# A change to a kernel

A Trainium2 kernel in raw Bass. Each change is traced through the code before it is run; then its result is given, and at the end why.

## The inputs

The reference program's inputs, by name, type and shape:

~~~text
L0_attn_x: float32 [2, 1024, 256]
L0_attn_W_kv_down: float32 [256, 64]
L0_attn_W_k_nope: float32 [64, 512]
L0_attn_W_k_rope: float32 [64, 256]
L0_attn_W_v: float32 [64, 512]
L0_attn_W_q_down: float32 [256, 192]
L0_attn_W_q_nope: float32 [192, 2048]
L0_attn_W_q_rope: float32 [192, 1024]
L0_attn_W_o: float32 [2048, 256]
L0_ffn_w1: float32 [1024, 256]
L0_ffn_b1: float32 [1024]
L0_ffn_w2: float32 [256, 1024]
L0_ffn_b2: float32 [256]
~~~

## The kernel

This version passes the check below. Parts that the changes do not touch are left out, as marked.

~~~python
from contextlib import ExitStack
import concourse.bass as bass
from concourse import mybir
P = 128
B, T, D = 2, 1024, 256
H, HKV = 16, 4
ROPE, NOPE, VD = 64, 128, 128
LAT, QR = 64, 192
INNER = 1024
LN_EPS, Q_EPS, QMAX = 1e-5, 1e-8, 127.0
SCALE = float(ROPE + NOPE) ** -0.5
MAGIC = 12582912.0
MASKED = -1e30
LOWEST = -3e38
N = B * T
NT = T // P
TT = N // P
REP = H // HKV
STEPS = B * REP
CH = 512
VC = LAT + 1
F32, F32R, F16, BF16, U32 = (mybir.dt.float32, mybir.dt.float32r, mybir.dt.float16, mybir.dt.bfloat16,
                             mybir.dt.uint32)
ALU, ACT, AX = mybir.AluOpType, mybir.ActivationFunctionType, mybir.AxisListType
def score_chunks():
    chunks = []
    for j in range(NT):
        q, left = j * P, T - j * P
        while left:
            w = left if left <= CH else (CH if left - CH >= 2 * P else left - 2 * P)
            chunks.append((j, q - P, 2 * P, P) if w == P else (j, q, w, w))
            q, left = q + w, left - w
    return chunks
KEY_BANKS = ((0, 1), (2, 5))
WVO_BANKS = (0, 1, 2, 5)
FT_BANKS = (0, 1, 2, 5, 6)
CHUNKS = score_chunks()
NC = len(CHUNKS)
ENDS = [max(c for c, x in enumerate(CHUNKS) if x[0] == j) + 1 for j in range(NT)]
SBANKS, PFRING, PRING = 3, 4, 4
assert NC % SBANKS == 0 and NC % PFRING == 0 and NT % PRING == 0
MAX_UNITS = [[(7, 0)], [(6, 0)], [(5, 0)], [(4, 0)], [(3, 0), (2, CH)], [(1, 0), (0, CH)]]
NU = len(MAX_UNITS)
USES = NU + 1
MAX_SLOT = {0: (1, 2), 1: (1, 3), 2: (1, 4), 3: (1, 5), 5: (1, 6), 6: (2, 0), 7: (2, 1)}
assert [u for _, u in sorted((m * -NT + slot, u) for slot, (m, u) in MAX_SLOT.items())] == list(range(USES))
QHI_SLOT = 4
MISC = [
# ... lines 49 to 53 left out
MISC_TURN = B * sum(len(m) for m in MISC)
MISC_BASE = 6
def misc_index(s, kind, k):
    n = sum(len(MISC[t % REP]) for t in range(s))
    return n + [x[1:] for x in MISC[s % REP]].index((kind, k))
def build(nc, x, w_kv_down, w_k_nope, w_k_rope, w_v, w_q_down, w_q_nope, w_q_rope, w_o, w1, b1, w2, b2,
          cos_rows, sin_rows, out):
    with ExitStack() as ctx:
        def sb(name, shape, dt, where=ctx):
            return where.enter_context(nc.sbuf_tensor(name, shape, dt))
        def sem(name):
            return ctx.enter_context(nc.semaphore(name))
        wq_dram = nc.dram_tensor("wq_split", [H, P, 4 * P], F32).ap()
        kr_dram = nc.dram_tensor("k_rotated", [B, HKV, ROPE, 2, T], F32).ap()
        acc = sb("acc", [P, TT, D], F32)
# ... lines 69 to 89 left out
        sm = {}
# ... lines 91 to 100 left out
        def ps(name, shape):
            return ctx.enter_context(nc.psum_tensor(name, shape, F32))
# ... lines 103 to 131 left out
        w1_sb, w2_sb = (w[:, :, :, :].bitcast(F32).rearrange("p h k m -> p (h k m)").rearrange("p (t n) -> p t n", t=t)
                        for w, t in zip(w_split, (INNER // P, D // P)))
        w1q = wqr_a[:, :, :].rearrange("p h r -> p (h r)").bitcast(BF16).rearrange("p (t d) -> p t d", d=D)
        w2q = wqr_r[:, :, :].rearrange("p h r -> p (h r)").bitcast(BF16).rearrange("p (t d) -> p t d", d=INNER)
# ... lines 136 to 172 left out
        S = {n: sem(n) for n in names}
# ... lines 174 to 183 left out
        NPART = 4
        PT = TT // NPART
        def q_of(m):
            return (m % STEPS) // REP, m % REP
        @block.sync
        def _(sp):
            def load_x(t):
                sp.dma_start(acc[:, t * PT:(t + 1) * PT, :], x_tok[:, t * PT:(t + 1) * PT, :]).then_inc(x_parts[t], 16)
            def load_wqn(g):
                c = slice(g * REP * NOPE, (g + 1) * REP * NOPE)
                sp.dma_start(wqn_a[g % 2][:, :], w_q_nope[0:P, c]).then_inc(wqn_in[g % 2], 16)
                sp.dma_start(wqn_r[g % 2][:, :], w_q_nope[P:QR, c]).then_inc(wqn_in[g % 2], 16)
# ... lines 196 to 210 left out
            for g in range(HKV):
# ... lines 212 to 215 left out
                sp.wait_ge(S["wqr_lo"], 2 * (g + 1))
                sp.wait_ge(S["wqk_hi"], 3 * (g + 1))
                sp.wait_ge(S["wqk_lo"], 3 * (g + 1))
                sp.dma_start(wq_dram[g * REP:(g + 1) * REP].rearrange("h p (k m) -> p h k m", k=4),
                             w_split[g % 2][:, :, :, :].bitcast(F32)).then_inc(wq_stored[g % 2], 16)
            sp.wait_ge(S["down_psum"], 2 * NPART)
            sp.wait_ge(S["wkr_split"], 3)
            sp.wait_ge(S["wqk_psum"], HKV)
            sp.wait_ge(wq_stored[0], 16 * 2)
            for r in range(REP):
                sp.dma_start(wq[r][:, :, :].bitcast(F32), wq_dram[r].rearrange("p (k m) -> p k m", k=4)).then_inc(wq_in[r], 16)
            sp.dma_start(w1_sb, w1.rearrange("(p t) n -> p t n", p=P)).then_inc(S["w12_in"], 16)
            sp.wait_ge(wq_stored[1], 16 * 2)
            sp.dma_start(w2_sb, w2.rearrange("(t p) n -> p t n", p=P)).then_inc(S["w12_in"], 16)
            def store_keys(n):
                gp, t = n // 4, n % 4
                b, cb = t // 2, slice(t % 2 * CH, (t % 2 + 1) * CH)
                sp.wait_ge(S["kr_hi"], n + 1)
                sp.wait_ge(S["kr_lo"], n + 1)
                sp.dma_start(kr_dram[b, 2 * gp:2 * gp + 2, :, :, cb].rearrange("g r k t -> (g r) k t"),
                             k_split[n % 2][:, :, :].bitcast(F32)).then_inc(kr_stored[n % 2], 16)
            for b in range(B):
                for n in range(2 * b, 2 * b + 2):
                    store_keys(n)
# ... lines 240 to 243 left out
            sp.wait_ge(S["xq_done"], 1)
            sp.wait_ge(S["xt_psum"], 2 * NPART)
            sp.dma_start(acc[:, :, :], x_tok).then_inc(S["acc_in"], 16)
            for n in range(4, 8):
                store_keys(n)
# ... lines 249 to 251 left out
            def row_of_maxima(n, s):
                sp.wait_ge(S["m_cast_done"], n + 1)
                for k in range(2):
                    sp.dma_start(m_row[s % 2][k:k + 1, :], m_cast[:, k, :]).then_inc(S["m_row_in"], 16)
# ... lines 256 to 288 left out
        def _(pool):
# ... lines 290 to 305 left out
            def weight_low(g):
                hs, ws = slice(g * REP, (g + 1) * REP), w_split[g % 2]
                pool.wait_ge(S["wqr_hi"], 2 * (g + 1))
                for k, w in enumerate((wqr_a, wqr_r)):
                    pool.tensor_tensor(ws[:, :, 2 * k + 1, 0:ROPE], w[:, hs, :], ws[:, :, 2 * k, 0:ROPE], ALU.subtract)\
                        .then_inc(S["wqr_lo"], 1)
            for t in range(NPART):
                c = slice(PT * t, PT * t + PT)
                pool.wait_ge(S["var_done"], t + 1)
                pool.tensor_tensor(sm["rstd"][:, c], sm["var_eps"][:, c], sm["half"], ALU.pow).then_inc(S["rstd_done"], 1)
                if t == 2:
                    weight_low(0)
            for g in range(1, HKV):
                weight_low(g)
            pool.wait_ge(S["xmax_done"], 1)
            pool.partition_all_reduce(sm["xall"], sm["xrow"], P, bass.bass_isa.ReduceOp.max).then_inc(S["xall_done"], 1)
            for n in range(4):
                pool.wait_ge(S["kr_ab"], 2 * n + 2)
                pool.tensor_tensor(kt_a[n % 2][:, :], kt_a[n % 2][:, :], kt_b[:, :], ALU.add).then_inc(S["kr_sum"], 1)
                pool.wait_ge(S["kr_hi"], n + 1)
                pool.tensor_tensor(k_split[n % 2][:, 1, :], kt_a[n % 2][:, :], k_split[n % 2][:, 0, :], ALU.subtract)\
                    .then_inc(S["kr_lo"], 1)
            pool.wait_ge(S["kr_lo"], 4)
            HR = ROPE // 2
            def rotate(n, s, used):
                raw = q_raw[s % 2]
                pool.wait_ge(S["misc_used"], used)
                pool.tensor_tensor(q_swap[0:HR, :], raw[HR:ROPE, :], sin_sb[HR:ROPE, :], ALU.mult)\
                    .then_inc(S["pool_step"], 1)
                pool.wait_ge(S["pool_step"], 4 * n - 3)
                pool.tensor_tensor(q_swap[HR:ROPE, :], raw[0:HR, :], sin_sb[0:HR, :], ALU.mult)\
                    .then_inc(S["pool_step"], 1)
                pool.wait_ge(S["pool_step"], 4 * n - 2)
                pool.tensor_tensor(raw[0:ROPE, :], raw[0:ROPE, :], cos_sb[0:ROPE, :], ALU.mult)\
                    .then_inc(S["pool_step"], 1)
                pool.wait_ge(S["pool_step"], 4 * n - 1)
                pool.tensor_tensor(raw[0:ROPE, :], raw[0:ROPE, :], q_swap[:, :], ALU.add).then_inc(S["pool_step"], 1)
                pool.wait_ge(S["pool_step"], 4 * n)
                pool.sem_inc(S["rotated"], 1)
            def query_low(n, s):
                pool.wait_ge(S["qhi_done"], n + 1)
                pool.tensor_tensor(q_lo[s % 2][:, :], q_raw[s % 2][:, :], q_hi[s % 4][:, :], ALU.subtract)\
                    .then_inc(S["qlo_done"], 1)
                pool.wait_ge(S["qlo_done"], n + 1)
            pool.wait_ge(S["rotated"], 1)
            rotate(1, 1, 4)
            query_low(0, 0)
            query_low(1, 1)
            rotate(2, 2, 6)
            pool.sem_inc(S["prep_pool"], 1)
            for s in ("prep_pe", "prep_act", "prep_dve", "prep_sp"):
                pool.wait_ge(S[s], 1)
            pool.memset(o_norm[:, :, :], 0.0).then_inc(S["fill_o"], 1)
            pool.memset(o_hi[0][:, :].bitcast(F32), 0.0).then_inc(S["fill_o"], 1)
            pool.memset(o_lo[0][:, :].bitcast(F32), 0.0).then_inc(S["fill_o"], 1)
            pool.wait_ge(S["fill_o"], 3)
            with pool.Fori(0, HKV) as g:
                for s in range(STEPS):
# ... lines 364 to 369 left out
            pool.wait_ge(S["f_hrow"], 1)
            pool.partition_all_reduce(sm["hall"], sm["hrow"], P, bass.bass_isa.ReduceOp.max).then_inc(S["f_hall"], 1)
        @block.scalar
        def _(act):
# ... lines 374 to 380 left out
            def xt(t):
                for k in range(2):
                    act.wait_ge(S["xt_psum"], 2 * t + k + 1)
                    if t >= 2:
                        act.wait_ge(S["down_psum"], 2 * (t - 1))
                    act.activation(xt_hi[t % 2][:, k, :], bank[2 * (t % 2) + k], ACT.Copy)\
                       .then_inc(S["xt_hi_done"], 1)
            def down(t):
                b, c, cb = t // 2, slice(t * CH, (t + 1) * CH), slice(t % 2 * CH, (t % 2 + 1) * CH)
                ranks, rest = bank[2 * (t % 2)], bank[2 * (t % 2) + 1]
                act.wait_ge(S["down_psum"], 2 * t + 1)
                act.activation(qc_hi[:, c], ranks, ACT.Copy).then_inc(S["down_hi"], 1)
                act.wait_ge(S["down_psum"], 2 * t + 2)
                act.activation(qc_rest[0:LAT, c], rest[0:LAT, :], ACT.Copy).then_inc(S["down_hi"], 1)
                act.activation(k_hi[b][LAT:P, cb], rest[LAT:P, :], ACT.Copy).then_inc(S["down_hi"], 1)
                act.activation(kv_f[LAT:P, c], rest[LAT:P, :], ACT.Copy).then_inc(S["down_hi"], 1)
            def weight_turned(g):
                if g:
                    act.wait_ge(S["wqk_psum"], g)
                for k in range(2):
                    act.wait_ge(S["wqt_psum"], 2 * g + k + 1)
                    act.activation(wqn_t[:, 2 * k:2 * k + 2, :],
                                   bank[4 + k][:, 0:2 * QR].rearrange("p (h q) -> p h q", q=QR), ACT.Copy)\
                       .then_inc(S["wqt_copied"], 1)
# ... lines 405 to 422 left out
            for t in range(NPART):
# ... lines 424 to 429 left out
                if t + 2 < NPART:
                    xt(t + 2)
            def keys_high(n):
                act.wait_ge(S["kr_sum"], n + 1)
                if n >= 2:
                    act.wait_ge(kr_stored[n % 2], 16 * (n // 2))
                act.activation(k_split[n % 2][:, 0, :], kt_a[n % 2][:, :], ACT.Copy).then_inc(S["kr_hi"], 1)
            def query(n, s, idx, k):
                act.wait_ge(S["misc_full"], idx + 1)
                if k == 0 and n is not None:
                    act.wait_ge(S["qlo_done"], n - 1)
                act.activation(q_raw[s % 2][:, k * CH:(k + 1) * CH], misc[:, :], ACT.Copy).then_inc(S["misc_used"], 1)
            def query_high(n, s):
                act.wait_ge(S["rotated"], n + 1)
                act.activation(q_hi[s % 4][:, :], q_raw[s % 2][:, :], ACT.Copy).then_inc(S["qhi_done"], 1)
            def both_chunks(m):
                for k in range(2):
                    query(m if m == 2 else None, m, 2 * m + k, k)
            def turned_integers(i):
                act.wait_ge(S["ft_psum"], i + 1)
                src = bank[FT_BANKS[i % len(FT_BANKS)]].bitcast(BF16)
                if i < 4:
                    dst = qx_t[:, i // 2, (i % 2) * T:(i % 2 + 1) * T]
                elif i < 6:
                    dst = w1_t[:, i - 4, :]
                else:
                    dst, src = w2_t[:, 4 * (i - 6):4 * (i - 5), :], src.rearrange("p (t n) -> p t n", n=D)
                act.activation(dst, src, ACT.Copy).then_inc(S["ft_copied"], 1)
            def weight_integers(k, w, q, name, tiles):
                act.wait_ge(S["w_scaled"], 1)
                for t in range(tiles):
                    ins = act.activation(w[:, t, :], w[:, t, :], ACT.Copy, scale=sm["rw1s" if k == 0 else "rw2s"][:, t:t + 1],
                                         bias=MAGIC)
                ins.then_inc(S["w_rounded"], 1)
                act.wait_ge(S["wqr_lo"], 2 * HKV)
                act.wait_ge(S["w_rounded"], k + 1)
                act.activation(q, w, ACT.Copy, bias=-MAGIC).then_inc(S[name], 1)
            keys_high(0)
            keys_high(1)
            both_chunks(0)
            keys_high(2)
            keys_high(3)
            both_chunks(1)
            query_high(0, 0)
            for k in range(2):
                act.wait_ge(S["kvt_psum"], k + 1)
                act.activation(kv_tok[:, 8 * k:8 * k + 8, 0:LAT], bank[5 + k].rearrange("p (t l) -> p t l", l=LAT),
                               ACT.Copy).then_inc(S["kvt_hi"], 1)
            act.wait_ge(S["x_rounded"], 1)
            act.activation(xq, acc[:, :, :], ACT.Copy, bias=-MAGIC).then_inc(S["xq_done"], 1)
            keys_high(4)
            weight_integers(0, w1_sb, w1q, "w1q_done", INNER // P)
            for n in range(5, 8):
                keys_high(n)
            query_high(1, 1)
            for k in range(4):
                act.wait_ge(S["wvo_psum"], k + 1)
                act.activation(wvo_hi[:, 2 + 2 * k:4 + 2 * k, :], bank[WVO_BANKS[k]].rearrange("p (h n) -> p h n", n=D),
                               ACT.Copy, scale=sm["kpow"]).then_inc(S["wvo_hi_done"], 1)
            both_chunks(2)
            weight_integers(1, w2_sb, w2q, "w2q_done", D // P)
            for i in range(8):
                turned_integers(i)
            act.wait_ge(S["ft_copied"], 8)
            act.sem_inc(S["prep_act"], 1)
            act.sem_inc(S["exp_done"], SBANKS)
            for s in ("prep_pe", "prep_dve", "prep_pool", "prep_sp"):
                act.wait_ge(S[s], 1)
            def turn_high(pair, k, idx):
                act.wait_ge(S["misc_full"], idx + 1)
                act.activation(o_hi[pair][:, k * CH:(k + 1) * CH], misc[:, :], ACT.Copy).then_inc(S["o_hi_done"], 1)
# ... lines 501 to 546 left out
        def _(dve):
            step = [0]
            def chained(ins):
                step[0] += 1
                ins.then_inc(S["dve_step"], 1)
                dve.wait_ge(S["dve_step"], step[0])
            mv = sm["mean_var"].rearrange("p (t k) -> p t k", k=2)
            def statistics(t):
                dve.wait_ge(x_parts[t], 16)
                for i in range(PT):
                    ins = dve.bn_stats(bnst[:, i, :], acc[:, PT * t + i, :])
                chained(ins)
                for i in range(PT):
                    ins = dve.bn_aggr(mv[:, PT * t + i, :], bnst[:, i, :])
                chained(ins)
                dve.tensor_scalar(sm["var_eps"][:, PT * t:PT * t + PT], mv[:, PT * t:PT * t + PT, 1], LN_EPS, None,
                                  ALU.add).then_inc(S["var_done"], 1)
            def layernorm(t):
                dve.wait_ge(S["rstd_done"], t + 1)
                for i in range(PT):
                    k = PT * t + i
                    ins = dve.tensor_scalar(acc[:, k, :], acc[:, k, :], mv[:, k, 0:1], sm["rstd"][:, k:k + 1],
                                            ALU.subtract, ALU.mult)
                ins.then_inc(S["xn_done"], 1)
            def swapped_key_weights():
                dve.wait_ge(S["wkr_in"], 16)
                halves = wkr[LAT:P, 0:2, :].rearrange("p k (g a r) -> p k g a r", g=HKV, a=2)
                for a in range(2):
                    ins = dve.tensor_scalar(halves[:, 1, :, a, :], halves[:, 0, :, 1 - a, :], -1.0, None, ALU.mult)
                    if a == 0:
                        chained(ins)
                ins.then_inc(S["wkr_split"], 1)
            def xt_low(t):
                for k in range(2):
                    dve.wait_ge(S["xt_hi_done"], 2 * t + k + 1)
                    dve.tensor_tensor(xt_lo[t % 2][:, k, :], bank[2 * (t % 2) + k], xt_hi[t % 2][:, k, :], ALU.subtract)\
                       .then_inc(S["xt_lo_done"], 1)
            def down_low(t):
                b, c, cb = t // 2, slice(t * CH, (t + 1) * CH), slice(t % 2 * CH, (t % 2 + 1) * CH)
                ranks, rest = bank[2 * (t % 2)], bank[2 * (t % 2) + 1]
                dve.wait_ge(S["down_hi"], 4 * t + 1)
                dve.tensor_tensor(qc_lo[:, c], ranks, qc_hi[:, c], ALU.subtract).then_inc(S["down_lo"], 1)
                dve.wait_ge(S["down_hi"], 4 * t + 4)
                dve.tensor_tensor(qc_rest[LAT:P, c], rest[0:LAT, :], qc_rest[0:LAT, c], ALU.subtract)\
                   .then_inc(S["down_lo"], 1)
                dve.tensor_tensor(k_lo[b][LAT:P, cb], rest[LAT:P, :], k_hi[b][LAT:P, cb], ALU.subtract)\
                   .then_inc(S["down_lo"], 1)
            def weight_low(g):
                ws = w_split[g % 2]
                dve.wait_ge(S["wqk_hi"], 3 * (g + 1))
                pk = bank[6].rearrange("p (k h l) -> p k h l", k=2, l=LAT)
                dve.tensor_tensor(ws[:, :, 1, ROPE:P], pk[:, 0], ws[:, :, 0, ROPE:P], ALU.subtract)\
                   .then_inc(S["wqk_lo"], 1)
                for o in (0, LAT):
                    dve.tensor_tensor(ws[o:o + LAT, :, 3, ROPE:P], pk[0:LAT, 1], ws[o:o + LAT, :, 2, ROPE:P],
                                      ALU.subtract).then_inc(S["wqk_lo"], 1)
# ... lines 603 to 607 left out
            def largest(t):
                dve.wait_ge(S["xn_done"], t + 1)
                dve.tensor_reduce(sm["xmax"][:, t:t + 1], acc[:, PT * t:PT * t + PT, :].rearrange("p t d -> p (t d)"),
                                  AX.X, ALU.max, apply_absolute_value=True).then_inc(S["xpart_done"], 1)
            layernorm(1)
            xt_low(0)
# ... lines 614 to 633 left out
            largest(3)
            dve.wait_ge(S["xpart_done"], NPART)
            dve.tensor_reduce(sm["xrow"], sm["xmax"], AX.X, ALU.max).then_inc(S["xmax_done"], 1)
            down_low(3)
            weight_low(3)
            def keys_products(n):
                cb = slice(n % 2 * CH, (n % 2 + 1) * CH)
                dve.wait_ge(S["kr_psum"], n + 1)
                if n >= 2:
                    dve.wait_ge(S["kr_lo"], n - 1)
                dve.tensor_tensor(kt_a[n % 2][:, :], bank[KEY_BANKS[n % 2][0]], cos_sb[:, cb], ALU.mult).then_inc(S["kr_ab"], 1)
                if n >= 1:
                    dve.wait_ge(S["kr_sum"], n)
                dve.tensor_tensor(kt_b[:, :], bank[KEY_BANKS[n % 2][1]], sin_sb[:, cb], ALU.mult).then_inc(S["kr_ab"], 1)
            def latent_powers():
                chained(dve.tensor_reduce(sm["kmax"][LAT:P, 0:1], kv_f[LAT:P, :], AX.X, ALU.max, apply_absolute_value=True))
                chained(dve.tensor_scalar(sm["kmax"][LAT:P, 1:2], sm["kmax"][LAT:P, 0:1], 1e-30, None, ALU.max))
                chained(dve.tensor_single_scalar(sm["kpow"][LAT:P, :].bitcast(U32), sm["kmax"][LAT:P, 1:2].bitcast(U32),
                                                 0x7F800000, ALU.bitwise_and))
                chained(dve.tensor_copy(sm["kpow"][0:LAT, :], sm["kpow"][LAT:P, :]))
                chained(dve.reciprocal(sm["rkpow"][LAT:P, :], sm["kpow"][LAT:P, :]))
                dve.tensor_scalar(kv_f[LAT:P, :], kv_f[LAT:P, :], sm["rkpow"][LAT:P, :], None, ALU.mult)\
                   .then_inc(S["kv_pow"], 1)
            mcol = sm["mcol"].rearrange("p (k i) -> p k i", k=2)
            def maxima(n, s, u):
                dve.wait_ge(S["max_done"], USES * n + (u + 1))
                dve.memset(sm["tick"], 0.0)
                for i, o in MAX_UNITS[u]:
                    w = (i + 1) * P
                    ins = dve.tensor_tensor_reduce(junk[:, o:o + w], pmax[:, o:o + w], cmask[:, T - w:T], 1.0, LOWEST,
                                                   ALU.add, ALU.max, mcol[:, s % 2, i:i + 1])
                ins.then_inc(S["max_read"], 1)
            def cast_maxima(n):
                dve.wait_ge(S["max_done"], USES * n + USES)
                dve.wait_ge(S["m_row_in"], 32 * n)
                dve.tensor_scalar(m_cast[:, 0, :], pmax[0:NT, 0:P], -1.0, None, ALU.mult).then_inc(S["m_split"], 1)
                dve.wait_ge(S["m_split"], n + 1)
                dve.scalar_tensor_tensor(out=m_cast[:, 1, :], in0=pmax[0:NT, 0:P], scalar=-1.0, in1=m_cast[:, 0, :],
                                         op0=ALU.mult, op1=ALU.subtract).then_inc(S["m_cast_done"], 1)
                dve.wait_ge(S["m_cast_done"], n + 1)
                dve.sem_inc(S["max_read"], 1)
            def pmax_use(n, s, u):
                if u < NU:
                    maxima(n, s, u)
                else:
                    cast_maxima(n)
            def normalise(n2, pv, half, odd, turned):
                hb = head[half][:, 0:4 * VC].rearrange("p (t c) -> p t c", c=VC)
                rc = sm["recip"][:, 4 * half:4 * half + 4]
                dve.wait_ge(S["pv_done"], pv)
                dve.reciprocal(rc, hb[:, :, LAT]).then_inc(S["norm_step"], 1)
                dve.wait_ge(S["norm_step"], n2)
                if turned is not None:
                    dve.wait_ge(S["misc_full"], turned)
                dve.tensor_tensor(o_norm[:, 4 * half:4 * half + 4, LAT * odd:LAT * odd + LAT], hb[:, :, 0:LAT],
                                  rc.unsqueeze(2).broadcast_to([P, 4, LAT]), ALU.mult).then_inc(S["head_read"], 1)
            def turn_low(pair, k, nth):
                dve.wait_ge(S["o_hi_done"], nth)
                c = slice(k * CH, (k + 1) * CH)
                dve.tensor_tensor(o_lo[pair][:, c], misc[:, :], o_hi[pair][:, c], ALU.subtract).then_inc(S["misc_used"], 1)
            def add_out(b, k, idx):
                dve.wait_ge(S["misc_full"], idx + 1)
                a = acc[:, NT * b + 2 * k:NT * b + 2 * k + 2, :]
                dve.tensor_tensor(a, misc[:, :].rearrange("p (t n) -> p t n", n=D), a, ALU.add).then_inc(S["misc_used"], 1)
            dve.wait_ge(S["tab_in"], 32)
            keys_products(0)
            keys_products(1)
            latent_powers()
            keys_products(2)
            keys_products(3)
            dve.wait_ge(S["xall_done"], 1)
            chained(dve.tensor_scalar(sm["sx"], sm["xall"], 1.0 / QMAX, Q_EPS, ALU.mult, ALU.max))
            chained(dve.reciprocal(sm["rsx"], sm["sx"]))
            xf = acc[:, :, :].rearrange("p t d -> p (t d)")
            dve.wait_ge(S["xt_psum"], 2 * NPART)
            dve.tensor_scalar(xf, xf, sm["rsx"], MAGIC, ALU.mult, ALU.add).then_inc(S["x_rounded"], 1)
            HR = ROPE // 2
            dve.wait_ge(S["misc_used"], 2)
            raw = q_raw[0]
            dve.tensor_tensor(q_swap[0:HR, :], raw[HR:ROPE, :], sin_sb[HR:ROPE, :], ALU.mult)
            chained(dve.tensor_tensor(q_swap[HR:ROPE, :], raw[0:HR, :], sin_sb[0:HR, :], ALU.mult))
            chained(dve.tensor_tensor(raw[0:ROPE, :], raw[0:ROPE, :], cos_sb[0:ROPE, :], ALU.mult))
            dve.tensor_tensor(raw[0:ROPE, :], raw[0:ROPE, :], q_swap[:, :], ALU.add).then_inc(S["rotated"], 1)
            for k in range(2):
                dve.wait_ge(S["kvt_hi"], k + 1)
                dve.tensor_tensor(kv_tok[:, 8 * k:8 * k + 8, VC:VC + LAT], bank[5 + k].rearrange("p (t l) -> p t l", l=LAT),
                                  kv_tok[:, 8 * k:8 * k + 8, 0:LAT], ALU.subtract).then_inc(S["kvt_lo"], 1)
            dve.wait_ge(S["w12_in"], 32)
            dve.tensor_reduce(sm["w1s"], w1_sb, AX.X, ALU.max, apply_absolute_value=True)
            chained(dve.tensor_reduce(sm["w2s"], w2_sb, AX.X, ALU.max, apply_absolute_value=True))
            for w in ("w1s", "w2s"):
                ins = dve.tensor_scalar(sm[w], sm[w], 1.0 / QMAX, Q_EPS, ALU.mult, ALU.max)
            chained(ins)
            dve.tensor_scalar(sm["s1"], sm["w1s"], sm["sx"], None, ALU.mult)
            for w in ("w1s", "w2s"):
                ins = dve.reciprocal(sm["r" + w], sm[w])
            chained(ins)
            dve.sem_inc(S["w_scaled"], 1)
            for n in range(4, 9):
                if n < 8:
                    keys_products(n)
                    dve.wait_ge(S["kr_ab"], 2 * n + 2)
                    dve.tensor_tensor(kt_a[n % 2][:, :], kt_a[n % 2][:, :], kt_b[:, :], ALU.add).then_inc(S["kr_sum"], 1)
                pmax_use(0, 0, n - 4)
                if n > 4:
                    m = n - 1
                    dve.wait_ge(S["kr_hi"], m + 1)
                    dve.tensor_tensor(k_split[m % 2][:, 1, :], kt_a[m % 2][:, :], k_split[m % 2][:, 0, :], ALU.subtract)\
                       .then_inc(S["kr_lo"], 1)
            for k in range(4):
                dve.wait_ge(S["wvo_hi_done"], k + 1)
                dve.scalar_tensor_tensor(out=wvo_lo[:, 2 + 2 * k:4 + 2 * k, :],
                                         in0=bank[WVO_BANKS[k]].rearrange("p (h n) -> p h n", n=D),
                                         scalar=sm["kpow"], in1=wvo_hi[:, 2 + 2 * k:4 + 2 * k, :],
                                         op0=ALU.mult, op1=ALU.subtract).then_inc(S["wvo_lo_done"], 1)
                pmax_use((5 + k) // USES, (5 + k) // USES, (5 + k) % USES)
            dve.wait_ge(S["acc_in"], 16)
            dve.sem_inc(S["prep_dve"], 1)
            dve.sem_inc(S["head_read"], 1)
            dve.sem_inc(S["lo_done"], PFRING)
            for s in ("prep_pe", "prep_act", "prep_pool", "prep_sp"):
                dve.wait_ge(S[s], 1)
            for i in (2, 3):
                dve.memset(p_hi[i][:, 0:2 * P], 1.0).then_inc(S["fill_p"], 1)
                dve.memset(p_lo[i][:, 0:2 * P], 0.0).then_inc(S["fill_p"], 1)
# ... lines 759 to 798 left out
            for k in range(2):
                dve.tensor_scalar(dg[:, k, :], identf[:, :], sm["w2s"][:, k:k + 1], None, ALU.mult).then_inc(S["f_dg"], 1)
            for i in range(32):
                t, c = i // 8, i % 8
# ... lines 803 to 806 left out
            dve.wait_ge(S["f_max"], 1)
            dve.tensor_reduce(sm["hrow"], sm["hmax"], AX.X, ALU.max).then_inc(S["f_hrow"], 1)
            dve.wait_ge(S["b2_in"], 32)
            for t in range(TT // 2):
                a = acc[:, 2 * t:2 * t + 2, :]
                dve.tensor_tensor(a, a, b2_row[:, :, :], ALU.add).then_inc(S["f_step"], 1)
            dve.wait_ge(S["f_hall"], 1)
            dve.tensor_scalar(sm["sh"], sm["hall"], 1.0 / QMAX, Q_EPS, ALU.mult, ALU.max).then_inc(S["f_step"], 1)
            dve.wait_ge(S["f_step"], TT // 2 + 1)
            dve.reciprocal(sm["rsh"], sm["sh"]).then_inc(S["f_step"], 1)
            dve.wait_ge(S["f_step"], TT // 2 + 2)
            dve.wait_ge(S["f_dgps"], 1)
            for k in range(2):
                dve.tensor_scalar(s2_row[:, k, :], bank[7][:, 0:D], sm["sh"], None, ALU.mult).then_inc(S["f_s2"], 1)
            for t in range(4):
                for hf in range(2):
                    h = hid[:, 4 * hf:4 * hf + 4, t * CH:(t + 1) * CH]
                    dve.tensor_scalar(h, h, sm["rsh"], MAGIC, ALU.mult, ALU.add).then_inc(S["f_round"], 1)
            def result(u):
                dve.wait_ge(S["f_out"], u + 1)
                if u >= 2:
                    dve.wait_ge(stored[u % 2], 16 * (u // 2))
                y = res[u % 2]
                dve.tensor_tensor(y[:, :, :], bank[u % 4].rearrange("p (t n) -> p t n", n=D), s2_row[:, :, :], ALU.mult)\
                   .then_inc(S["f_mul"], 1)
                dve.wait_ge(S["f_mul"], u + 1)
                dve.tensor_tensor(y[:, :, :], y[:, :, :], acc[:, 2 * u:2 * u + 2, :], ALU.add).then_inc(S["f_res"], 1)
            dve.wait_ge(S["f_s2"], 2)
            for u in range(TT // 2):
                result(u)
        @block.tensor
        def _(pe):
            def mm(dst, lhs, rhs, start, stop, last=None):
                ins = pe.matmul(dst, lhs, rhs, start=start, stop=stop, skip_group_check=True)
                if last is not None:
                    ins.then_inc(last, 1)
                return ins
            def split3(dst, lhs, rhs, last):
                n = len(lhs)
                for k in range(n):
                    (lh, ll), (rh, rl) = lhs[k], rhs[k]
                    mm(dst, lh, rh, k == 0, False)
                    mm(dst, lh, rl, False, False)
                    ins = mm(dst, ll, rh, False, k == n - 1)
                if last is not None:
                    ins.then_inc(last, 1)
            def turn_xn(t):
                pe.wait_ge(S["xn_done"], t + 1)
                if t >= 2:
                    pe.wait_ge(S["down_hi"], 4 * (t - 1))
                    pe.wait_ge(S["down_lo"], 3 * (t - 1))
                for k in range(2):
                    for i in range(PT):
                        ins = pe.transpose(bank[2 * (t % 2) + k][:, i * P:(i + 1) * P],
                                           acc[:, PT * t + i, k * P:(k + 1) * P], identf[:, :])
                    ins.then_inc(S["xt_psum"], 1)
            def down(t):
                pe.wait_ge(S["xt_lo_done"], 2 * t + 2)
                for m in range(2):
                    ms = slice(m * P, (m + 1) * P)
                    split3(bank[2 * (t % 2) + m], [(wd_hi[:, k, ms], wd_lo[:, k, ms]) for k in range(2)],
                           [(xt_hi[t % 2][:, k, :], xt_lo[t % 2][:, k, :]) for k in range(2)], S["down_psum"])
            def turn_weights(g):
                pe.wait_ge(wqn_in[g % 2], 32 * (g // 2 + 1))
                if g:
                    pe.wait_ge(S["wqt_copied"], 2 * g)
                for k in range(2):
                    o = bank[4 + k]
                    for hh in range(2):
                        cols = slice((2 * k + hh) * NOPE, (2 * k + hh + 1) * NOPE)
                        pe.transpose(o[:, hh * QR:hh * QR + P], wqn_a[g % 2][:, cols], identf[:, :])
                        ins = pe.transpose(o[:, hh * QR + P:(hh + 1) * QR], wqn_r[g % 2][:, cols],
                                           identf[0:QR - P, 0:QR - P])
                    ins.then_inc(S["wqt_psum"], 1)
            def join_weights(g):
                pe.wait_ge(S["wt_copied"], 1)
                pe.wait_ge(S["wqt_copied"], 2 * g + 2)
                if g:
                    pe.wait_ge(S["wqk_lo"], 3 * g)
                o = bank[6]
                for hh in range(REP):
                    mm(o[:, hh * LAT:(hh + 1) * LAT], wqn_t[:, hh, 0:P], wkv_t[:, g, :], True, True)
                    ins = mm(o[0:LAT, (REP + hh) * LAT:(REP + hh + 1) * LAT], wqn_t[:, hh, P:QR], wkv_t[:, g, :], True, True)
                ins.then_inc(S["wqk_psum"], 1)
# ... lines 891 to 908 left out
            def keys(n):
                gp, t = n // 4, n % 4
                b, cb = t // 2, slice(t % 2 * CH, (t % 2 + 1) * CH)
                if n < 2:
                    pe.wait_ge(S["down_lo"], 3 * (NPART - 1 + n))
                    pe.wait_ge(S["down_hi"], 4 * (NPART - 1 + n))
                else:
                    pe.wait_ge(S["kr_ab"], 2 * (n - 2) + 2)
                for k in range(2):
                    ms = slice(gp * P, (gp + 1) * P)
                    split3(bank[KEY_BANKS[n % 2][k]], [(wkr_hi[LAT:P, k, ms], wkr_lo[LAT:P, k, ms])],
                           [(k_hi[b][LAT:P, cb], k_lo[b][LAT:P, cb])], S["kr_psum"] if k else None)
            def query(b, r, k, idx):
                pe.wait_ge(S["misc_used"], idx)
                w = wq[r]
                c = slice(b * T + k * CH, b * T + (k + 1) * CH)
                mm(misc[:, :], w[:, 0, :], qc_hi[:, c], True, False)
                mm(misc[:, :], w[:, 0, :], qc_lo[:, c], False, False)
                mm(misc[:, :], w[:, 1, :], qc_hi[:, c], False, False)
                mm(misc[:, :], w[:, 2, :], qc_rest[:, c], False, False)
                mm(misc[:, :], w[:, 3, :], qc_rest[:, c], False, True, S["misc_full"])
            def first_queries(m):
                pe.wait_ge(wq_in[m], 16)
                for k in range(2):
                    query(0, m, k, 2 * m + k)
            def max_unit(n, s, u):
                b = (s % STEPS) // REP
                pe.wait_ge(S["max_read"], USES * n + u)
                for i, o in MAX_UNITS[u]:
                    w = max((i + 1) * P, 2 * P)
                    for c in range(0, w, CH):
                        cw = min(CH, w - c)
                        if w - c > CH and w - c - CH < 2 * P:
                            cw = CH
                        ins = mm(pmax[:, o + c:o + c + cw], q_hi[s % 4][:, i * P:(i + 1) * P], k_hi[b][:, c:c + cw],
                                 True, True)
                ins.then_inc(S["max_done"], 1)
            def pmax_use(n, s, u):
                if u < NU:
                    max_unit(n, s, u)
                else:
                    pe.wait_ge(S["max_read"], USES * n + NU)
                    pe.transpose(pmax[0:NT, 0:P], sm["mcol"][:, NT * (s % 2):NT * (s % 2 + 1)], identf[:, :])\
                      .then_inc(S["max_done"], 1)
# ... lines 953 to 980 left out
            def turn_pair(k, idx, read):
                pe.wait_ge(S["head_read"], read)
                pe.wait_ge(S["misc_used"], idx)
                for i in range(4):
                    ins = pe.transpose(misc[:, i * P:(i + 1) * P], o_norm[:, 4 * k + i, :], identf[:, :])
                ins.then_inc(S["misc_full"], 1)
            def out_tiles(k, entry, idx):
                pe.wait_ge(S["misc_used"], idx)
                for i in range(2):
                    ts_ = slice((2 * k + i) * P, (2 * k + i + 1) * P)
                    o = misc[:, i * D:(i + 1) * D]
                    for p in range(2):
                        hi = wvo_hi[:, bass.ds(entry + p, 1), :].rearrange("p a n -> p (a n)")
                        lo = wvo_lo[:, bass.ds(entry + p, 1), :].rearrange("p a n -> p (a n)")
                        mm(o, o_hi[p][:, ts_], hi, p == 0, False)
                        mm(o, o_hi[p][:, ts_], lo, False, False)
                        ins = mm(o, o_lo[p][:, ts_], hi, False, p == 1)
                ins.then_inc(S["misc_full"], 1)
            keys(0)
            keys(1)
            first_queries(0)
            keys(2)
            keys(3)
            first_queries(1)
            pe.wait_ge(S["kv_pow"], 1)
            pe.wait_ge(S["kr_ab"], 8)
            pe.wait_ge(S["wqk_lo"], 3 * HKV)
            for k in range(2):
                for i in range(8):
                    t = 8 * k + i
                    ins = pe.transpose(bank[5 + k][:, i * LAT:(i + 1) * LAT], kv_f[LAT:P, t * P:(t + 1) * P],
                                       identf[LAT:P, LAT:P])
                ins.then_inc(S["kvt_psum"], 1)
            for n in range(4, 8):
                if n == 5:
                    pe.wait_ge(S["kvt_lo"], 2)
                keys(n)
                if n == 4:
                    pe.wait_ge(S["qhi_done"], 1)
                    pe.wait_ge(kr_in[0], 32)
                pmax_use(0, 0, n - 4)
            pmax_use(0, 0, 4)
            pe.wait_ge(S["wo_in"], 16)
            pe.wait_ge(S["kr_ab"], 16)
            for k in range(4):
                for i in range(4):
                    h = 4 * k + i
                    row = LAT * (h % 2)
                    ins = mm(bank[WVO_BANKS[k]][row:row + LAT, (i // 2) * D:(i // 2 + 1) * D], wkv_t[:, HKV + h // REP, :],
                             wo_sb[:, h, :], True, True)
                ins.then_inc(S["wvo_psum"], 1)
                if 5 + k == USES:
                    pe.wait_ge(S["qhi_done"], 2)
                pmax_use((5 + k) // USES, (5 + k) // USES, (5 + k) % USES)
            first_queries(2)
            def turn_integers(i, tiles):
                if i >= len(FT_BANKS):
                    pe.wait_ge(S["ft_copied"], i - len(FT_BANKS) + 1)
                o = bank[FT_BANKS[i % len(FT_BANKS)]].bitcast(BF16)
                for k, tile in enumerate(tiles):
                    ins = pe.transpose(o[:, k * P:(k + 1) * P], tile, ident[:, :])
                ins.then_inc(S["ft_psum"], 1)
            pe.wait_ge(S["wvo_lo_done"], 4)
            pe.wait_ge(S["xq_done"], 1)
            for k in range(4):
                turn_integers(k, [xq[:, (k % 2) * 8 + i, (k // 2) * P:(k // 2 + 1) * P] for i in range(8)])
            pe.wait_ge(S["w1q_done"], 1)
            for k in range(2):
                turn_integers(4 + k, [w1q[:, i, k * P:(k + 1) * P] for i in range(8)])
            pe.wait_ge(S["w2q_done"], 1)
            for k in range(2):
                turn_integers(6 + k, [w2q[:, i % 2, 4 * k + i // 2::INNER // P] for i in range(8)])
# ... lines 1053 to 1130 left out
_INS = ["L0_attn_x", "L0_attn_W_kv_down", "L0_attn_W_k_nope", "L0_attn_W_k_rope", "L0_attn_W_v", "L0_attn_W_q_down",
        "L0_attn_W_q_nope", "L0_attn_W_q_rope", "L0_attn_W_o", "L0_ffn_w1", "L0_ffn_b1", "L0_ffn_w2", "L0_ffn_b2"]
def rotation_tables():
    import numpy as np
    theta = (np.float32(1.0) / np.power(np.float32(10000.0), np.arange(0, ROPE, 2, dtype=np.float32) / np.float32(ROPE))
             ).astype(np.float32)
    ang = np.outer(theta, np.arange(T, dtype=np.float32)).astype(np.float32)
    cos, sin = np.cos(ang.astype(np.float64)), np.sin(ang.astype(np.float64))
    return (np.concatenate([cos] * 4).astype(np.float32),
            np.concatenate([sin, -sin] * 2).astype(np.float32))
def kernel(**inputs):
# ... lines 1142 to 1146 left out
    for name in _INS:
        a = np.ascontiguousarray(inputs[name])
        arrays[f"in_{name}"] = a
        args.append(nc.dram_tensor(f"in_{name}", a.shape, mybir.dt.from_np(a.dtype), kind="ExternalInput").ap())
    for name, a in zip(("cos", "sin"), rotation_tables()):
        arrays[f"in_{name}"] = a
        args.append(nc.dram_tensor(f"in_{name}", a.shape, F32, kind="ExternalInput").ap())
    out = nc.dram_tensor("out_x", (B, T, D), F32, kind="ExternalOutput").ap()
# ... lines 1155 to 1158 left out
~~~

## The check

Each version is built for the chip and then run in the instruction-level simulator with its race detector on. The run must end, and the outputs must be finite and agree with the reference within bounds. A version can fail by a data race, a semaphore race, a deadlock, NaN or inf, wrong values, a read of memory that it has not written, or a refusal by the build. The simulator fills memory that was never written with NaN and refuses most reads of bytes that still belong to an earlier tile.

## Change 1, to the kernel above

~~~diff
--- before.py
+++ after.py
@@ -222,11 +222,14 @@
             sp.wait_ge(S["wkr_split"], 3)
             sp.wait_ge(S["wqk_psum"], HKV)
             sp.wait_ge(wq_stored[0], 16 * 2)
-            for r in range(REP):
+            def load_wq(r):
                 sp.dma_start(wq[r][:, :, :].bitcast(F32), wq_dram[r].rearrange("p (k m) -> p k m", k=4)).then_inc(wq_in[r], 16)
+            load_wq(0)
             sp.dma_start(w1_sb, w1.rearrange("(p t) n -> p t n", p=P)).then_inc(S["w12_in"], 16)
             sp.wait_ge(wq_stored[1], 16 * 2)
             sp.dma_start(w2_sb, w2.rearrange("(t p) n -> p t n", p=P)).then_inc(S["w12_in"], 16)
+            for r in range(1, REP):
+                load_wq(r)
             def store_keys(n):
                 gp, t = n // 4, n % 4
                 b, cb = t // 2, slice(t % 2 * CH, (t % 2 + 1) * CH)
@@ -319,13 +322,15 @@
                 weight_low(g)
             pool.wait_ge(S["xmax_done"], 1)
             pool.partition_all_reduce(sm["xall"], sm["xrow"], P, bass.bass_isa.ReduceOp.max).then_inc(S["xall_done"], 1)
-            for n in range(4):
+            def keys_sum(n):
                 pool.wait_ge(S["kr_ab"], 2 * n + 2)
                 pool.tensor_tensor(kt_a[n % 2][:, :], kt_a[n % 2][:, :], kt_b[:, :], ALU.add).then_inc(S["kr_sum"], 1)
                 pool.wait_ge(S["kr_hi"], n + 1)
                 pool.tensor_tensor(k_split[n % 2][:, 1, :], kt_a[n % 2][:, :], k_split[n % 2][:, 0, :], ALU.subtract)\
                     .then_inc(S["kr_lo"], 1)
-            pool.wait_ge(S["kr_lo"], 4)
+                pool.wait_ge(S["kr_lo"], n + 1)
+            keys_sum(0)
+            keys_sum(1)
             HR = ROPE // 2
             def rotate(n, s, used):
                 raw = q_raw[s % 2]
@@ -351,6 +356,8 @@
             rotate(1, 1, 4)
             query_low(0, 0)
             query_low(1, 1)
+            keys_sum(2)
+            keys_sum(3)
             rotate(2, 2, 6)
             pool.sem_inc(S["prep_pool"], 1)
             for s in ("prep_pe", "prep_act", "prep_dve", "prep_sp"):
@@ -467,27 +474,28 @@
             keys_high(0)
             keys_high(1)
             both_chunks(0)
-            keys_high(2)
-            keys_high(3)
-            both_chunks(1)
-            query_high(0, 0)
             for k in range(2):
                 act.wait_ge(S["kvt_psum"], k + 1)
                 act.activation(kv_tok[:, 8 * k:8 * k + 8, 0:LAT], bank[5 + k].rearrange("p (t l) -> p t l", l=LAT),
                                ACT.Copy).then_inc(S["kvt_hi"], 1)
+            both_chunks(1)
+            query_high(0, 0)
+            weight_integers(0, w1_sb, w1q, "w1q_done", INNER // P)
+            keys_high(2)
+            keys_high(3)
             act.wait_ge(S["x_rounded"], 1)
             act.activation(xq, acc[:, :, :], ACT.Copy, bias=-MAGIC).then_inc(S["xq_done"], 1)
             keys_high(4)
-            weight_integers(0, w1_sb, w1q, "w1q_done", INNER // P)
-            for n in range(5, 8):
-                keys_high(n)
             query_high(1, 1)
+            keys_high(5)
+            weight_integers(1, w2_sb, w2q, "w2q_done", D // P)
+            keys_high(6)
+            keys_high(7)
             for k in range(4):
                 act.wait_ge(S["wvo_psum"], k + 1)
                 act.activation(wvo_hi[:, 2 + 2 * k:4 + 2 * k, :], bank[WVO_BANKS[k]].rearrange("p (h n) -> p h n", n=D),
                                ACT.Copy, scale=sm["kpow"]).then_inc(S["wvo_hi_done"], 1)
             both_chunks(2)
-            weight_integers(1, w2_sb, w2q, "w2q_done", D // P)
             for i in range(8):
                 turned_integers(i)
             act.wait_ge(S["ft_copied"], 8)
@@ -699,14 +707,16 @@
             keys_products(0)
             keys_products(1)
             latent_powers()
-            keys_products(2)
-            keys_products(3)
-            dve.wait_ge(S["xall_done"], 1)
-            chained(dve.tensor_scalar(sm["sx"], sm["xall"], 1.0 / QMAX, Q_EPS, ALU.mult, ALU.max))
-            chained(dve.reciprocal(sm["rsx"], sm["sx"]))
-            xf = acc[:, :, :].rearrange("p t d -> p (t d)")
-            dve.wait_ge(S["xt_psum"], 2 * NPART)
-            dve.tensor_scalar(xf, xf, sm["rsx"], MAGIC, ALU.mult, ALU.add).then_inc(S["x_rounded"], 1)
+            dve.wait_ge(S["w12_in"], 32)
+            dve.tensor_reduce(sm["w1s"], w1_sb, AX.X, ALU.max, apply_absolute_value=True)
+            chained(dve.tensor_reduce(sm["w2s"], w2_sb, AX.X, ALU.max, apply_absolute_value=True))
+            for w in ("w1s", "w2s"):
+                ins = dve.tensor_scalar(sm[w], sm[w], 1.0 / QMAX, Q_EPS, ALU.mult, ALU.max)
+            chained(ins)
+            for w in ("w1s", "w2s"):
+                ins = dve.reciprocal(sm["r" + w], sm[w])
+            chained(ins)
+            dve.sem_inc(S["w_scaled"], 1)
             HR = ROPE // 2
             dve.wait_ge(S["misc_used"], 2)
             raw = q_raw[0]
@@ -718,23 +728,20 @@
                 dve.wait_ge(S["kvt_hi"], k + 1)
                 dve.tensor_tensor(kv_tok[:, 8 * k:8 * k + 8, VC:VC + LAT], bank[5 + k].rearrange("p (t l) -> p t l", l=LAT),
                                   kv_tok[:, 8 * k:8 * k + 8, 0:LAT], ALU.subtract).then_inc(S["kvt_lo"], 1)
-            dve.wait_ge(S["w12_in"], 32)
-            dve.tensor_reduce(sm["w1s"], w1_sb, AX.X, ALU.max, apply_absolute_value=True)
-            chained(dve.tensor_reduce(sm["w2s"], w2_sb, AX.X, ALU.max, apply_absolute_value=True))
-            for w in ("w1s", "w2s"):
-                ins = dve.tensor_scalar(sm[w], sm[w], 1.0 / QMAX, Q_EPS, ALU.mult, ALU.max)
-            chained(ins)
+            dve.wait_ge(S["xall_done"], 1)
+            chained(dve.tensor_scalar(sm["sx"], sm["xall"], 1.0 / QMAX, Q_EPS, ALU.mult, ALU.max))
             dve.tensor_scalar(sm["s1"], sm["w1s"], sm["sx"], None, ALU.mult)
-            for w in ("w1s", "w2s"):
-                ins = dve.reciprocal(sm["r" + w], sm[w])
-            chained(ins)
-            dve.sem_inc(S["w_scaled"], 1)
-            for n in range(4, 9):
+            chained(dve.reciprocal(sm["rsx"], sm["sx"]))
+            xf = acc[:, :, :].rearrange("p t d -> p (t d)")
+            dve.wait_ge(S["xt_psum"], 2 * NPART)
+            dve.tensor_scalar(xf, xf, sm["rsx"], MAGIC, ALU.mult, ALU.add).then_inc(S["x_rounded"], 1)
+            for n in range(2, 9):
                 if n < 8:
                     keys_products(n)
+                if 4 <= n < 8:
                     dve.wait_ge(S["kr_ab"], 2 * n + 2)
                     dve.tensor_tensor(kt_a[n % 2][:, :], kt_a[n % 2][:, :], kt_b[:, :], ALU.add).then_inc(S["kr_sum"], 1)
-                pmax_use(0, 0, n - 4)
+                pmax_use(0, 0, n - 2)
                 if n > 4:
                     m = n - 1
                     dve.wait_ge(S["kr_hi"], m + 1)
@@ -746,7 +753,8 @@
                                          in0=bank[WVO_BANKS[k]].rearrange("p (h n) -> p h n", n=D),
                                          scalar=sm["kpow"], in1=wvo_hi[:, 2 + 2 * k:4 + 2 * k, :],
                                          op0=ALU.mult, op1=ALU.subtract).then_inc(S["wvo_lo_done"], 1)
-                pmax_use((5 + k) // USES, (5 + k) // USES, (5 + k) % USES)
+                if k < 2:
+                    pmax_use(1, 1, k)
             dve.wait_ge(S["acc_in"], 16)
             dve.sem_inc(S["prep_dve"], 1)
             dve.sem_inc(S["head_read"], 1)
@@ -999,11 +1007,8 @@
             keys(0)
             keys(1)
             first_queries(0)
-            keys(2)
-            keys(3)
-            first_queries(1)
             pe.wait_ge(S["kv_pow"], 1)
-            pe.wait_ge(S["kr_ab"], 8)
+            pe.wait_ge(S["kr_ab"], 4)
             pe.wait_ge(S["wqk_lo"], 3 * HKV)
             for k in range(2):
                 for i in range(8):
@@ -1011,15 +1016,16 @@
                     ins = pe.transpose(bank[5 + k][:, i * LAT:(i + 1) * LAT], kv_f[LAT:P, t * P:(t + 1) * P],
                                        identf[LAT:P, LAT:P])
                 ins.then_inc(S["kvt_psum"], 1)
-            for n in range(4, 8):
-                if n == 5:
+            first_queries(1)
+            for n in range(2, 9):
+                if n == 3:
                     pe.wait_ge(S["kvt_lo"], 2)
-                keys(n)
-                if n == 4:
+                if n < 8:
+                    keys(n)
+                if n == 2:
                     pe.wait_ge(S["qhi_done"], 1)
                     pe.wait_ge(kr_in[0], 32)
-                pmax_use(0, 0, n - 4)
-            pmax_use(0, 0, 4)
+                pmax_use(0, 0, n - 2)
             pe.wait_ge(S["wo_in"], 16)
             pe.wait_ge(S["kr_ab"], 16)
             for k in range(4):
@@ -1029,9 +1035,10 @@
                     ins = mm(bank[WVO_BANKS[k]][row:row + LAT, (i // 2) * D:(i // 2 + 1) * D], wkv_t[:, HKV + h // REP, :],
                              wo_sb[:, h, :], True, True)
                 ins.then_inc(S["wvo_psum"], 1)
-                if 5 + k == USES:
+                if k == 0:
                     pe.wait_ge(S["qhi_done"], 2)
-                pmax_use((5 + k) // USES, (5 + k) // USES, (5 + k) % USES)
+                if k < 2:
+                    pmax_use(1, 1, k)
             first_queries(2)
             def turn_integers(i, tiles):
                 if i >= len(FT_BANKS):
~~~

### Trace

1. The diff, in its order.
 - SP: `load_wq(0)` stays ahead of the w1 load, and `load_wq(1..3)` move behind the w2 load. Touches `wq[r]`, `wq_in[r]`, `w_split` under `w1_sb`/`w2_sb`, `w12_in`.
 - Pool: the loop over n = 0..3 becomes `keys_sum(n)`, with a wait on `kr_lo` in each call. `keys_sum(0)` and `(1)` run first; `(2)` and `(3)` come after `query_low(1, 1)`.
 - ACT: `kvt_hi` copies move before `both_chunks(1)`, `weight_integers(0)` before `keys_high(2)`, `query_high(1, 1)` between `keys_high(4)` and `keys_high(5)`, and `weight_integers(1)` before `keys_high(6)`.
 - DVE: weight scales move behind `latent_powers()`. The x scale and rounding move behind `kvt_lo`. The loop becomes n = 2..8 with `pmax_use(0, 0, n - 2)`.
 - DVE, wvo loop: `pmax_use(1, 1, k)` for k < 2.
 - PE: `keys(2)`, `keys(3)` enter a loop n = 2..8, the kvt transposes come before `first_queries(1)`, and the wait on `kr_ab` drops from 8 to 4. The wait on `qhi_done` 2 moves to k == 0, with `pmax_use(1, 1, k)` for k < 2.

2. SP. Does a load of `wq[1]` now overtake its data? It reads `wq_dram[1]`, part of the g = 0 store, and `sp.wait_ge(wq_stored[0], 16 * 2)` still precedes all loads. w1 goes into `w_split[0]` after that wait, and w2 into `w_split[1]` after `wq_stored[1]` reaches 32. SP waits on nothing of the new key order up to there, so `w12_in` reaches 32 and `wq_in[1]` gets its 16.

3. The pmax count. Previously batch n = 4..8 did uses 0..4 and k = 0..3 did global uses 5, 6, 7, 8. Now n = 2..8 does uses 0..6 of (0, 0), and k = 0, 1 does uses 0, 1 of (1, 1). Total 9 on both engines, as before. PE waits `max_read` at USES*n + u: 0..6, then 7, 8. These agree.

4. PE banks. kvt transposes write banks 5 and 6. Bank 5 was read last by `keys_products(1)`, whose second product is the fourth `kr_ab`, so `pe.wait_ge(S["kr_ab"], 4)` covers it. Bank 6 is covered by `wqk_lo` at 12. The next writer of bank 5 is `keys(3)`, since KEY_BANKS[1] = (2, 5). The wait `if n == 3: pe.wait_ge(S["kvt_lo"], 2)` stands before it, and `kvt_lo` follows `kvt_hi` in each half. `keys(2)` writes banks 0 and 1 after `kr_ab` 2. No conflict.

5. misc on PE and ACT. `first_queries(1)` waits `misc_used` 2 and 3. ACT raises these in `both_chunks(0)` and the first half of `both_chunks(1)`. Between them ACT waits for `kvt_psum` 1, 2, which PE issues before `first_queries(1)` and which need only `kv_pow` from `latent_powers()`. No cycle there.

6. The weight path. `weight_integers(0, ...)` waits `w_scaled` 1. DVE reaches it after `keys_products(0)`, `(1)`, `latent_powers()` and `w12_in` 32. The reciprocals are chained before `dve.sem_inc(S["w_scaled"], 1)`, so `rw1s` is complete. ACT's in-place write of `w1_sb` follows DVE's reduction of it. `sm["s1"]` now reads `sx` after its chained write. `rsx` is chained before use.

7. DVE first trips. `keys_products(0)` needs only `kr_psum` 1 and, from the wait before it, `tab_in` 32; `keys_products(1)` needs `kr_sum` 1 for `kt_b`, which Pool's `keys_sum(0)` gives. Then the scales, `misc_used` 2, the rotation and `rotated` = 1, `kvt_lo` = 2, `xall_done`, `x_rounded`. Each producer is upstream.

8. Pool by hand. `keys_sum(0)`: `kr_sum` = 1, waits `kr_hi` 1 (ACT `keys_high(0)`), `kr_lo` = 1. `keys_sum(1)`: `kr_sum` = 2, `kr_lo` = 2. Then `rotated` 1 from DVE. `rotate(1, 1, 4)` waits `misc_used` 4, given by `both_chunks(1)`, and ends with `rotated` = 2. `query_low(0, 0)` waits `qhi_done` 1, given by ACT's `query_high(0, 0)`. `query_low(1, 1)` executes `pool.wait_ge(S["qhi_done"], n + 1)` with n = 1, so it needs 2. Only after that do `keys_sum(2)` and `keys_sum(3)` come.

9. Who raises `qhi_done` to 2? ACT's `query_high(1, 1)`. In the new ACT order: `query_high(0, 0)`, `weight_integers(0)`, `keys_high(2)`, `keys_high(3)`, `xq`, `keys_high(4)`, `query_high(1, 1)`. `keys_high(2)` begins with `act.wait_ge(S["kr_sum"], n + 1)`, that is `kr_sum` >= 3.

10. Can `kr_sum` reach 3 from elsewhere? The printed increments are Pool's `keys_sum` and DVE's add, which is under `if 4 <= n < 8`. DVE at n = 2: `keys_products(2)` waits `kr_lo` 1 and `kr_sum` 2, both met, and `pmax_use(0, 0, 0)` runs because PE has `qhi_done` 1 and, from SP, `kr_in[0]`. At n = 3: `keys_products(3)` waits `kr_lo` 2, met, multiplies `kt_a`, then `dve.wait_ge(S["kr_sum"], n)` needs 3. DVE stops before n = 4 and cannot supply the count.
 So the cycle is: Pool holds at `qhi_done` >= 2 with value 1; ACT holds at `kr_sum` >= 3 with value 2; the third `kr_sum` is behind Pool's wait, and the second `qhi_done` is behind ACT's. Every schedule meets it, since each engine's program order fixes it. In the old order Pool finished all four sums before any `query_low`, so ACT's `keys_high(2)` could not wait on a `query_low`.

11. Do left-out lines break the cycle? The printed ACT sequence from `keys_high(0)` to `query_high(1, 1)` is unbroken, as is Pool's from `keys_sum(0)` to `keys_sum(3)`. The omitted `kr_in` lines on SP concern loads of stored keys and come after store waits; if anything SP stalls too, since `store_keys(2)` waits `kr_hi` 3.

12. Remaining places. PE runs on to `keys(3)`, `max_unit(0, 0, 1)` and then `keys(4)` after `kr_ab` 6, then stops at `keys(5)` on `kr_ab` 8. The moved `weight_integers(1)` still has `w_rounded` 2 as its second count, and lies beyond the stall. No unordered access was found among the instructions that run before the stall: `q_swap` passes from DVE to Pool through `rotated`, and `kt_b` is guarded by `kr_sum`.

13. Weighing. The bank, misc and weight moves close. The mutual wait of steps 8 to 10 is certain and needs no particular timing: Pool at `query_low(1, 1)`, ACT at `keys_high(2)`, DVE at `keys_products(3)`. The forecast is a deadlock in the prologue.

Verdict before the run: it deadlocks (chance of passing: 3 in 100).

### Result

The version deadlocked.

~~~text
DeadlockException: Deadlock detected!
simulate(): machine quiescent with 45 timeline(s) still parked — deadlock:
  core 0 I-115: parked on SemWait { wait: SyncWait { sync_type: semaphore, id: 137, ant_name: Some("kr_hi"), wait_mode: sem_ge_imm, wait_value: Some(3), wait_reg: None }, receive_overhead_ns: 0 }
  core 0 I-2083: parked on SemWait { wait: SyncWait { sync_type: semaphore, id: 136, ant_name: Some("kr_sum"), wait_mode: sem_ge_imm, wait_value: Some(3), wait_reg: None }, receive_overhead_ns: 7 }
  core 0 I-369: parked on SemWait { wait: SyncWait { sync_type: semaphore, id: 175, ant_name: Some("qhi_done"), wait_mode: sem_ge_imm, wait_value: Some(2), wait_reg: None }, receive_overhead_ns: 35 }
  core 0 I-3777: parked on SemWait { wait: SyncWait { sync_type: semaphore, id: 170, ant_name: Some("max_read"), wait_mode: sem_ge_imm, wait_value: Some(2), wait_reg: None }, receive_overhead_ns: 29 }
[cut]
~~~

## Trying a fix

Steps 8 to 10 found it: `qhi_done` 2 is Pool's wait and `kr_sum` 3 is ACT's. `kr_hi` 3 is SP's `store_keys(2)`; `max_read` 2 is PE's `max_unit(0, 0, 2)`, before step 12's `keys(5)`. Moving two sums ahead of `query_low(1, 1)` leaves ACT's new order intact.

~~~diff
--- before.py
+++ after.py
@@ -356,7 +356,7 @@
             rotate(1, 1, 4)
             query_low(0, 0)
-            query_low(1, 1)
             keys_sum(2)
             keys_sum(3)
+            query_low(1, 1)
             rotate(2, 2, 6)
             pool.sem_inc(S["prep_pool"], 1)
~~~

Pool now raises `kr_sum` to 3 and 4 with only `qhi_done` 1 behind it, so ACT passes `keys_high(2)` and `(3)` and reaches `query_high(1, 1)`. DVE's sums from n = 4 still start after `kr_sum` 4, and its `kr_lo` increments after 4. `q_raw[1]` stays untouched until `query_low(1, 1)`. The remaining risk is a second fault behind the stall, perhaps in the left-out store, load or alias lines; it looks small. Chance of passing: 86 in 100.

The patched version passed the check.

The run confirms that the reordered Pool calls let the version finish and pass in the simulator; it was not run on a chip. The patch cures the fault and gives up one part of the change: `query_low(1, 1)` no longer precedes the last two sums. ACT's `query_high(1, 1)` ahead of `keys_high(2)` would be another place, untested. "`kr_sum` 3 is ACT's" is more than the message shows: DVE's `keys_products(3)` waits for the same count. The forecast's remark on left-out lines was a guess.

## Why change 1 failed

The decisive rule comes from the code: each engine runs its waits in program order, so two engines stop for ever when the increment that each one waits for lies behind the other's unmet wait.

The kernel before the change was protected because Pool ran all four sums before any `query_low`.

A chip would hang too (not run): the Trainium skill's page "Debugging Trainium Hangs" lists an unsatisfiable set of semaphore waits as a cause.

The trace in hindsight. Steps 8 to 10 decided it.

Step 12 is false in "then stops at `keys(5)` on `kr_ab` 8". After `keys(4)` PE runs `pmax_use(0, 0, 2)`, which waits `max_read` >= 2. DVE has raised it once, at n = 2, and is stuck inside `keys_products(3)`. PE therefore stops one call earlier.

Step 5 is false in "need only `kv_pow`": before the kvt transposes PE also waits for `kr_ab` 4 and `wqk_lo` 12, as step 4 names. DVE raises `kr_ab` to 4 in `keys_products(1)`, ahead of `latent_powers()`, so its finding of no cycle there stands.

Step 10 took the arrival of `kr_in[0]` from left-out SP lines; the parked `max_read` wait fits PE having passed it. The parked `kr_hi` wait bears out step 11's remark that SP stalls too. The patched version passed with the bank, misc and weight moves in place, in the simulator only.

To carry over. When one engine's work is reordered, as with Pool's key sums moved behind query steps, list for each wait the increment it needs and every wait ahead of that increment on its producer, and check that none of them returns to work still behind the first wait.
